# A change to a kernel

A Trainium2 kernel in raw Bass. Each change is traced through the code before it is run; then its result is given, and at the end why.

## The inputs

The reference program's inputs, by name, type and shape:

~~~text
L0_attn_a_x: float32 [4, 1024, 256]
L0_attn_a_norm_w: float32 [256]
L0_attn_a_in_proj_w: float32 [1024, 256]
L0_attn_a_conv_w: float32 [512, 1, 4]
L0_attn_a_conv_b: float32 [512]
L0_attn_a_x_proj_w: float32 [48, 512]
L0_attn_a_dt_proj_w: float32 [512, 16]
L0_attn_a_dt_proj_b: float32 [512]
L0_attn_a_A_log: float32 [512, 16]
L0_attn_a_D_param: float32 [512]
L0_attn_a_out_proj_w: float32 [256, 512]
L0_attn_b_wq: float32 [256, 256]
L0_attn_b_wk: float32 [256, 256]
L0_attn_b_wv: float32 [256, 256]
L0_attn_b_wo: float32 [256, 256]
L0_attn_b_Aq: float32 [256, 8]
L0_attn_b_Bq: float32 [8, 256]
L0_attn_b_Av: float32 [256, 8]
L0_attn_b_Bv: float32 [8, 256]
L0_ffn_fast_b: float32 [16, 16]
L0_ffn_w_fc: float32 [1024, 256]
L0_ffn_w_proj: float32 [256, 1024]
L0_ffn_u: float32 [1024, 16]
L0_ffn_v: float32 [16, 256]
L0_ffn_gate: float32 []
L1_attn_a_W_qkv: float32 [768, 256]
L1_attn_a_b_qkv: float32 [768]
L1_attn_b_ln1_w: float32 [256]
L1_attn_b_ln1_b: float32 [256]
L1_attn_b_q_w: float32 [256, 256]
L1_attn_b_q_b: float32 [256]
L1_attn_b_k_w: float32 [256, 256]
L1_attn_b_k_b: float32 [256]
L1_attn_b_v_w: float32 [256, 256]
L1_attn_b_v_b: float32 [256]
L1_attn_b_o_w: float32 [256, 256]
L1_attn_b_o_b: float32 [256]
L1_attn_b_ln2_w: float32 [256]
L1_attn_b_ln2_b: float32 [256]
L1_attn_b_fc_w: float32 [1024, 256]
L1_attn_b_fc_b: float32 [1024]
L1_attn_b_proj_w: float32 [256, 1024]
L1_attn_b_proj_b: float32 [256]
L1_ffn_gate_w: float32 [256, 8]
L1_ffn_gate_bias: float32 [8]
L1_ffn_w_gate: float32 [8, 256, 128]
L1_ffn_w_up: float32 [8, 256, 128]
L1_ffn_w_down: float32 [8, 128, 256]
L1_ffn_sw_gate: float32 [256, 256]
L1_ffn_sw_up: float32 [256, 256]
L1_ffn_sw_down: float32 [256, 256]
~~~

## The kernel

This version passes the check below. Parts that the changes do not touch are left out, as marked.

~~~python
from contextlib import ExitStack
import numpy as np
import concourse.bass as bass
from concourse import mybir
from concourse.alu_op_type import AluOpType as ALU
F32 = mybir.dt.float32
BF16 = mybir.dt.bfloat16
ACT = mybir.ActivationFunctionType
AX = mybir.AxisListType
P = 128
B, L, D = 4, 1024, 256
T = B * L
TILES = T // P
GT = 4
G = TILES // GT
GN = GT * P
# ... lines 17 to 19 left out
HB = HID // P
class Ctx:
    def __init__(self, nc, ins, stack):
        self.nc, self.ins, self.stack, self.stage = nc, ins, stack, ""
        self.x = self.keep("x", [P, TILES * D])
        self.ident = self.keep("ident", [P, P])
        self.prepared = {}
        self.x_loaded = [nc.alloc_semaphore(f"x_loaded{i}") for i in range(3)]
    def keep(self, name, shape, dt=F32):
        return self.stack.enter_context(self.nc.sbuf_tensor(name, shape, dt))
# ... lines 30 to 33 left out
class Local:
# ... lines 35 to 37 left out
        self.stack = ExitStack().__enter__()
# ... lines 39 to 45 left out
    def sb(self, name, shape, dt=F32):
        return self.stack.enter_context(self.nc.sbuf_tensor(f"{self.stage}_{name}", shape, dt))
    def ps(self, name, shape, dt=F32):
        return self.stack.enter_context(self.nc.psum_tensor(f"{self.stage}_{name}", shape, dt))
    def sem(self, name):
        self.sems.append(self.nc.alloc_semaphore(f"{self.stage}_{name}"))
        return self.sems[-1]
# ... lines 53 to 57 left out
        self.ve = s.sb("var_eps", [P, GT])
        self.rstd = s.sb("rstd", [P, GT])
        self.half = s.sb("minus_half", [P, GT])
# ... lines 61 to 89 left out
    def normalise(self, dve, g, first=False):
        dve.wait_ge(self.rstd_ready, g + 1)
        if not first:
            dve.wait_ge(self.xn_used, g)
        for j in range(GT):
            dve.tensor_scalar(self.xn[:, j, :], self.c.x_tile(self.tile(g, j)), self.mv[:, j, 0:1],
                              self.rstd[:, j:j + 1], ALU.subtract, ALU.mult).then_inc(self.xn_ready, 1)
    def transposes(self, pe, g, first=False):
# ... lines 98 to 131 left out
    def normalise(self, dve, g, z_of, first=False):
        dve.wait_ge(self.rstd_ready, g + 1)
        for j in range(GT):
            dve.tensor_scalar(z_of(j), self.c.x_tile(self.tile(g, j)), self.mv[:, j, 0:1],
                              self.rstd[:, j:j + 1], ALU.subtract, ALU.mult).then_inc(self.z_ready, 1)
        dve.wait_ge(self.r2_ready, g + 1)
        if not first:
            dve.wait_ge(self.xn_used, g)
        for j in range(GT):
            dve.wait_ge(self.z_ready, g * GT + j + 1)
            dve.tensor_scalar(self.xn[:, j, :], z_of(j), self.r2[:, j:j + 1], None, ALU.mult).then_inc(self.xn_ready, 1)
# ... lines 143 to 149 left out
RING = 4
# ... lines 151 to 157 left out
def stage_mamba(c):
    nc = c.nc
    bc = nc.dram_tensor("mamba_bc", (2 * NS, T), F32, kind="Internal").ap()
# ... lines 161 to 192 left out
        def sem(n):
            return S[n]
# ... lines 195 to 211 left out
                    sp.dma_start(dst, src).then_inc(sem("loaded"), 16)
# ... lines 213 to 307 left out
                pe.wait_ge(sem("loaded"), 16 * 7)
# ... lines 309 to 445 left out
                act.wait_ge(sem("loaded"), 16 * 7)
# ... lines 447 to 511 left out
                dve.wait_ge(sem("loaded"), 16 * 7)
# ... lines 513 to 528 left out
def prepare_ffn(c):
# ... lines 530 to 534 left out
    with Local(c, "ffnprep") as s:
# ... lines 536 to 538 left out
        half = s.sb("half", [P, HB + KD])
# ... lines 540 to 551 left out
        loaded, small_loaded = s.sem("loaded"), s.sem("small_loaded")
        step, uf_ready, uf_scaled = s.sem("step"), s.sem("uf_ready"), s.sem("uf_scaled")
        tern_ready, tr_ready, tr_used = s.sem("tern_ready"), s.sem("tr_ready"), s.sem("tr_used")
        diag_ready, scale_filled = s.sem("diag_ready"), s.sem("scale_filled")
        rows = [(wfc[:, b, :], hi[:, b, 0:D], D) for b in range(HB)] + \
# ... lines 557 to 793 left out
AH, AD = 16, 16
PARTS = 6
KS = PARTS * AD
KM = KS + 2
Q_TILES = L // P
HG = 4
QUADS = AH // HG
VP = 32
BLOCKS = 2 * QUADS
# ... lines 803 to 811 left out
def stage_attn(c):
    nc = c.nc
    with Local(c, "attn") as s:
# ... lines 815 to 827 left out
        qT = s.sb("qT", [KM, 2, AH, 512], BF16)
        kT = s.sb("kT", [KM, AH, L], BF16)
        v = s.sb("v", [P, Q_TILES, AH, AD])
        vh = s.sb("vh", [P, 2, HG, Q_TILES, VP])
# ... lines 832 to 838 left out
        rec = s.sb("rec", [P, 2, GT, HG])
# ... lines 840 to 845 left out
        def sem(n):
            return S[n]
# ... lines 848 to 860 left out
        for step in range(-LEAD, KSTEPS + 3):
# ... lines 862 to 873 left out
        RING = items
        with nc.Block() as block:
# ... lines 876 to 879 left out
                    sp.dma_start(w[:, :, i * D:(i + 1) * D], c.ins[n].rearrange("(k p) n -> p k n", p=P)).then_inc(sem("loaded"), 16)
                sp.dma_start(wo[:, :, :], c.ins["attn_wo"].rearrange("(k p) n -> p k n", p=P)).then_inc(sem("loaded"), 16)
                for i, n in enumerate("qv"):
                    sp.dma_start(loraA[:, i, :], c.ins[f"attn_A{n}T"]).then_inc(sem("loaded"), 16)
                    sp.dma_start(loraB[:, i, :], c.ins[f"attn_B{n}"]).then_inc(sem("loaded"), 16)
# ... lines 885 to 892 left out
            def _(pe):
# ... lines 894 to 943 left out
                def values(b, step):
                    n, first, last = block_of(step)
                    half, q = n % 2, n // 2
                    kt, at, size = STEPS[step % PER]
                    pe.wait_ge(sem("exp_ready"), b * (KSTEPS * HG) + step * HG + HG + START["exp_ready"])
                    if first:
                        pe.wait_ge(sem("vh_ready"), b * QUADS + q + 1 + START["vh_ready"])
                        pe.wait_ge(sem("ov_ready"), b * BLOCKS + n + 1)
                    for j in range(HG):
                        mm = pe.matmul(banks[j * VP:(j + 1) * VP, 6 + half, at - half * 512:at - half * 512 + size],
                                       vh[:, q % 2, j, kt, :], probs[step % 2][:, j, 0:size], start=first, stop=last,
                                       skip_group_check=True)
                    mm.then_inc(sem("pv_done"), 1)
# ... lines 957 to 961 left out
                def turn(b, n):
                    at_ring = slot(b, ("turn", n))
                    pe.wait_ge(sem("ov_ready"), b * BLOCKS + n + 1 + START["ov_ready"])
                    for t in range(GT):
                        mm = pe.transpose(banks[:, at_ring, t * P:(t + 1) * P],
                                          ov[:, n % 2 * 512 + t * P:n % 2 * 512 + (t + 1) * P], c.ident[:, :])
                    mm.then_inc(sem("ring_filled"), 1)
                def heads(b):
# ... lines 970 to 983 left out
                pe.sem_inc(sem("pv_done"), START["pv_done"])
                pe.wait_ge(sem("loaded"), 16 * 10)
# ... lines 986 to 994 left out
                    pe.wait_ge(sem("ov_ready"), b * BLOCKS + START["ov_ready"])
# ... lines 996 to 1053 left out
                        pool.wait_ge(sem("pv_done"), b * KSTEPS + (q - 1) * PER + START["pv_done"])
# ... lines 1055 to 1065 left out
            def _(act):
                def evac(b, t, i):
                    act.wait_ge(sem("stT_filled"), (b * Q_TILES + t) * 4 + i + 1)
                    rows = KS if i < 2 else KM
                    heads8 = slice(i % 2 * 8, i % 2 * 8 + 8)
                    if i < 2:
                        dst = qT[0:rows, t // GT, heads8, t % GT * P:(t % GT + 1) * P]
                    else:
                        dst = kT[0:rows, heads8, t * P:(t + 1) * P]
# ... lines 1075 to 1088 left out
                        act.wait_ge(sem("pv_done"), b * KSTEPS + step - 1 + START["pv_done"])
                    act.activation(probs[step % 2][:, j, 0:size], banks[:, SLOTS + (step * HG + j) % SLOTS, 0:size], ACT.Exp, scale=AD ** -0.5)\
                       .then_inc(sem("exp_ready"), 1)
                def copy_sums(b, n):
                    act.wait_ge(sem("pv_done"), b * KSTEPS + starts(n + 1) + START["pv_done"])
                    turned = AT["turn", n - 2] if n >= 2 else AT["turn", n + BLOCKS - 2] - RING
                    act.wait_ge(sem("ring_used"), b * RING + turned + 1 + START["ring_used"])
                    act.copy(ov[:, n % 2 * 512:(n % 2 + 1) * 512], banks[:, 6 + n % 2, :]).then_inc(sem("ov_ready"), 1)
                def heads(b):
                    for step in range(KSTEPS + 2):
                        for j in range(HG):
                            if step < KSTEPS:
                                exps(b, step, j)
                        for n in range(BLOCKS):
                            if step == starts(n + 1) + 1:
                                copy_sums(b, n)
                for n in ("evac_act", "exp_ready", "oT_ready", "ov_ready"):
                    act.sem_inc(sem(n), START[n])
                act.wait_ge(sem("loaded"), 16 * 10)
# ... lines 1108 to 1130 left out
            def _(dve):
                def rotate(b, t):
# ... lines 1133 to 1136 left out
                    qk = banks[:, at, :].rearrange("p (h d) -> p h d", d=AD)
# ... lines 1138 to 1141 left out
                    for e in range(2):
                        last = dve.tensor_tensor(rb2[:, :, :, e], qk2[:, :, :, 1 - e],
# ... lines 1144 to 1171 left out
                def block_max(b, n):
                    half, N0 = n % 2, b * BLOCKS + n
# ... lines 1174 to 1185 left out
                def normalise(b, n):
                    q, half, item = n // 2, n % 2, AT["turn", n]
                    dve.wait_ge(sem("ring_filled"), b * RING + item + 1)
                    oo = banks[:, item % SLOTS, :].rearrange("p (t j d) -> p t j d", j=HG, d=VP)
                    dve.reciprocal(rec[:, half, :, :], oo[:, :, :, AD]).then_inc(sem("rec_ready"), 1)
                    dve.wait_ge(sem("rec_ready"), b * BLOCKS + n + 1)
                    dve.tensor_tensor(o[:, half * GT:half * GT + GT, q * (HG * AD):(q + 1) * (HG * AD)].rearrange("p t (j d) -> p t j d", d=AD),
                                      oo[:, :, :, 0:AD], rec[:, half, :, :].unsqueeze(3).to_broadcast((P, GT, HG, AD)), ALU.mult)\
                       .then_inc(sem("ring_used"), 1)
                def heads(b):
# ... lines 1196 to 1214 left out
                dve.wait_ge(sem("loaded"), 16 * 10)
# ... lines 1216 to 1245 left out
NH, HDIM = 16, 16
SEQ = B
LIN_SCALE = HDIM ** -0.5 * SEQ ** -0.5
def stage_lin(c):
    nc = c.nc
    with Local(c, "lin") as s:
# ... lines 1252 to 1254 left out
        qkv = s.sb("qkv", [P, 2, SEQ, 3, D])
        score = s.sb("score", [P, SEQ, SEQ * NH])
        qk = s.sb("qk", [P, 2, SEQ * D])
# ... lines 1258 to 1260 left out
        loaded, qkv_filled, qkv_copied, biased = s.sem("loaded"), s.sem("qkv_filled"), s.sem("qkv_copied"), s.sem("biased")
# ... lines 1262 to 1264 left out
        def walk(engine, one):
            one(0, 0, False, True, True)
            with engine.Fori(0, (G - 4) // 2) as m:
                one(m * 2 + 1, 1, True, True, True)
                one(m * 2 + 2, 0, True, True, True)
            one(G - 3, 1, True, True, True)
            one(G - 2, 0, True, True, False)
            one(G - 1, 1, True, False, False)
        x4 = c.x[:, :].rearrange("p (q n) -> p q n", q=SEQ)
        with nc.Block() as block:
# ... lines 1275 to 1347 left out
            def _(dve):
                def scores(g, slot, first=False):
# ... lines 1350 to 1361 left out
                def products(g, slot, first=False):
# ... lines 1363 to 1365 left out
                    for q in range(SEQ):
                        for t in range(SEQ):
                            last = dve.tensor_tensor(pv[:, q, t * D:(t + 1) * D].rearrange("p (h d) -> p h d", d=HDIM),
# ... lines 1369 to 1396 left out
SB_ = 2
ROUTED_SCALE = 2.5
TOP_K = 2
SLOT_TILES = T * TOP_K // P + E
ROW = D + 1
# ... lines 1402 to 1410 left out
def prepare_moe(c):
    return {"we": c.keep("moe_we", [P, E, WE]), "ws": c.keep("moe_ws", [P, KD, 2, SB_, P]), "wsd": c.keep("moe_wsd", [P, SB_, D]),
# ... lines 1413 to 1415 left out
            "xd": {n: c.nc.dram_tensor(f"moe_slots_{n}", (SLOT_TILES * P, ROW), F32, kind="Internal").ap() for n in ("moe1", "moe2")},
            "yd": c.nc.dram_tensor("moe_rows", (TOP_K * T, D), F32, kind="Internal").ap(),
            "loaded": c.nc.alloc_semaphore("moe_loaded"), "pad_loaded": c.nc.alloc_semaphore("moe_pad_loaded"),
            "xd_padded": c.nc.alloc_semaphore("moe_xd_padded")}
MOE_LOADS = 4 * KD + 8
def load_moe_weights(c, sp):
# ... lines 1422 to 1433 left out
    sp.dma_start(w["order"][:, :], c.ins["moe_order"].to_broadcast((P, E))).then_inc(w["loaded"], 16)
    sp.dma_start(w["count"][:, :, :], c.ins["moe_count"]).then_inc(w["loaded"], 16)
    sp.dma_start(w["ids"][:, :, :], c.ins["moe_ids"]).then_inc(w["loaded"], 16)
    sp.dma_start(w["starts"][:, :], c.ins["moe_starts"].to_broadcast((P, SLOT_TILES))).then_inc(w["loaded"], 16)
    sp.wait_ge(w["pad_loaded"], 16)
    for n in ("moe1", "moe2"):
        sp.dma_start(w["xd"][n].rearrange("(n p) d -> p n d", p=P),
                     w["pad"][:, :].unsqueeze(1).to_broadcast((P, SLOT_TILES, ROW))).then_inc(w["xd_padded"], 16)
def stage_moe(c, name, out=None):
# ... lines 1443 to 1447 left out
    with Local(c, name) as s:
        st = s.sb("bn_stats", [P, TILES, 6])
        mv = s.sb("moments", [P, TILES, 2])
        ve = s.sb("var_eps", [P, TILES])
        rstd = s.sb("rstd", [P, TILES])
        half = s.sb("minus_half", [P, GT])
        eps = s.sb("eps", [P, GT])
        xr = s.sb("rows", [P, TILES, ROW])
# ... lines 1456 to 1460 left out
        tmp = s.sb("masked", [P, TILES, E])
# ... lines 1462 to 1472 left out
        slot = s.sb("slot", [P, E, TILES])
# ... lines 1474 to 1477 left out
        which = s.sb("which", [1, SLOT_TILES])
# ... lines 1479 to 1501 left out
        first_added, both_added, stored = s.sem("first_added"), s.sem("both_added"), s.sem("stored")
        def xT_at(k, at, n):
            return xT[:, k * T + at:k * T + at + n]
        with ExitStack() as banks:
            def ps(n, shape):
                return banks.enter_context(nc.psum_tensor(f"{name}_{n}", shape, F32))
# ... lines 1508 to 1514 left out
            with nc.Block() as block:
                @block.sync
                def _(sp):
                    def load(i):
                        sp.dma_start(xg[:, i % XRING, :], xd[i * P:(i + 1) * P, :]).then_inc(xg_loaded[i % XRING], 16)
# ... lines 1520 to 1531 left out
                    if out is not None:
                        for g in range(G):
                            b, v = g // 2, g % 2
                            sp.wait_ge(both_added, g * GT + GT)
                            sp.dma_start(out[b, v * GN:(v + 1) * GN, :].rearrange("(n p) d -> p n d", p=P),
                                         c.x[:, g * GT * D:(g + 1) * GT * D].rearrange("p (n d) -> p n d", d=D)).then_inc(stored, 16)
                        sp.wait_ge(stored, 16 * G)
                @block.gpsimd
                def _(pool):
                    pool.memset(half[:, :], -0.5).then_inc(half_ready, 1)
                    pool.memset(eps[:, :], EPS).then_inc(half_ready, 1)
                    pool.wait_ge(half_ready, 2)
                    for g in range(G):
                        at = slice(g * GT, (g + 1) * GT)
                        pool.wait_ge(moments_ready, g * GT + GT)
                        pool.tensor_tensor(ve[:, at], mv[:, at, 1], eps[:, :], ALU.add).then_inc(eps_added, 1)
                        pool.wait_ge(eps_added, g + 1)
                        pool.tensor_tensor(rstd[:, at], ve[:, at], half[:, :], ALU.pow).then_inc(rstd_ready, 1)
# ... lines 1550 to 1570 left out
                def _(pe):
# ... lines 1572 to 1587 left out
                    def up(n):
                        g, b, to = n // SB_, n % SB_, units[n % 2]
# ... lines 1590 to 1641 left out
                    def h_T(rnd, r):
                        pe.wait_ge(h2_ready, rnd * XRING + r + 1)
                        pe.transpose(htp[r % 2], h2[:, r % 2, :], c.ident[:, :]).then_inc(hT_filled, 1)
# ... lines 1645 to 1656 left out
                    def round_(rnd, first=False, last=False):
                        up_at, down_at = weights_at(rnd)
                        for r in range(XRING):
                            if r < XRING - 1:
                                rows_T(rnd, r + 1)
                            elif not last:
                                rows_T(rnd + 1, 0)
                            gate_up(rnd, r, up_at[r])
                            if not (first and r < 1):
                                h_T(rnd if r >= 1 else rnd - 1, (r - 1) % XRING)
                            if not (first and r < Y_LAG):
                                rows_down(rnd if r >= Y_LAG else rnd - 1, (r - Y_LAG) % XRING, down_at[r], first)
# ... lines 1669 to 1678 left out
                def _(act):
                    def copy_out(g):
                        act.wait_ge(tr_ready, g + 1)
                        for k in range(KD):
                            act.copy(xT_at(k, g * GN, GN), trp[:, k, :]).then_inc(xT_ready, 1)
# ... lines 1684 to 1694 left out
                    def rows_T(rnd, r):
                        act.wait_ge(xgT_filled, rnd * XRING + r + 1)
                        act.copy(xgT[:, r % 2, :], xgp[r % 2]).then_inc(xgT_ready, 1)
# ... lines 1698 to 1700 left out
                    def round_(rnd, last=False):
                        for r in range(XRING):
                            if r < XRING - 1:
                                rows_T(rnd, r + 1)
                            elif not last:
                                rows_T(rnd + 1, 0)
                            rows_silu(rnd, r)
# ... lines 1708 to 1712 left out
                def _(dve):
# ... lines 1714 to 1725 left out
                    def normalise(g):
                        dve.wait_ge(rstd_ready, g + 1)
                        for t in range(g * GT, (g + 1) * GT):
                            dve.tensor_scalar(xr[:, t, 0:D], c.x_tile(t), mv[:, t, 0:1], rstd[:, t:t + 1], ALU.subtract,
                                              ALU.mult).then_inc(xn_ready, 1)
# ... lines 1731 to 1788 left out
                    def table():
# ... lines 1790 to 1796 left out
                        for to, src in ((tab[:, 0:ROUNDS, 0, :], by_round), (tab[:, 0:ROUNDS, 1, Y_LAG:], by_round[:, :, 0:XRING - Y_LAG]),
                                        (tab[:, 1:ROUNDS + 1, 1, 0:Y_LAG], by_round[:, :, XRING - Y_LAG:])):
                            dve.tensor_scalar(to, src, -1.0, float(WE), ALU.add, ALU.mult).then_inc(tab_ready, 1)
# ... lines 1800 to 1841 left out
                    def round_(rnd, first=False, second=False):
                        for r in range(XRING):
                            rows_h(rnd, r)
                            if not (first and r < 1):
                                rows_hT(rnd if r >= 1 else rnd - 1, (r - 1) % XRING)
                            if not (first and r < Y_LAG):
                                rows_y(rnd if r >= Y_LAG else rnd - 1, (r - Y_LAG) % XRING, first or (second and r < Y_LAG))
# ... lines 1849 to 1863 left out
                            dve.wait_ge(first_added, t + 1)
                            dve.scalar_tensor_tensor(c.x_tile(t), xr[:, t, 0:D], w[:, 1, t:t + 1], c.x_tile(t), ALU.mult,
                                                     ALU.add).then_inc(both_added, 1)
MH, MD = 16, 16
# ... lines 1868 to 1876 stand in the diff
        w0 = s.sb("w0", [P, KD, 3 * D])
        w = s.sb("w", [P, KD, 3 * D])
        b0 = s.sb("b0", [P, 3 * D])
        bias = s.sb("bias", [P, 3 * D])
        ln = s.sb("ln", [P, KD, 4])
        qkv = s.sb("qkv", [P, GT, 3 * D])
        low = s.sb("low", [P, GT, 2 * D])
        expo = s.sb("expo", [P, GT, 2 * D])
        qp = s.ps("qp", [P, 2, 1024])
        loaded, w_ready, biasp_ready, bias_ready = s.sem("loaded"), s.sem("w_ready"), s.sem("biasp_ready"), s.sem("bias_ready")
        qkv_filled, qkv_biased, low_ready, exp_ready, qkv_ready = (s.sem("qkv_filled"), s.sem("qkv_biased"), s.sem("low_ready"),
                                                                   s.sem("exp_ready"), s.sem("qkv_ready"))
        with nc.Block() as block:
            @block.sync
            def _(sp):
                sp.dma_start(w0[:, :, :], c.ins["mix_wT"].rearrange("(k p) n -> p k n", p=P)).then_inc(loaded, 16)
                sp.dma_start(b0[:, :], c.ins["mix_b"].to_broadcast((P, 3 * D))).then_inc(loaded, 16)
# ... lines 1894 to 1903 stand in the diff
                    pe.wait_ge(norm.xT_ready, g * KD + KD)
                    for j in range(GT):
                        if not (first and j < 2):
                            pe.wait_ge(qkv_biased, g * GT + j - 1)
# ... lines 1908 to 1913 left out
                for n, size in ((0, 512), (512, 256)):
                    for k in range(KD):
                        mm = pe.matmul(qp[:, 0, n:n + size], ln[:, k, 1:2].to_broadcast((P, P)), w0[:, k, n:n + size],
# ... lines 1917 to 1922 left out
                with pe.Fori(1, G) as g:
                    norm.transposes(pe, g)
                    project(g)
            @block.gpsimd
            def _(pool):
# ... lines 1928 to 1935 stand in the diff
            def _(act):
                def exps(g, first=False):
                    for j in range(GT):
                        act.wait_ge(low_ready, g * GT + j + 1)
                        if not first:
                            act.wait_ge(qkv_ready, g * GT - GT + j + 1)
                        act.activation(expo[:, j, :], low[:, j, :], ACT.Exp).then_inc(exp_ready, 1)
                norm.copy_out(act, 0)
                exps(0, first=True)
                with act.Fori(1, G) as g:
                    norm.copy_out(act, g, qkv_filled, g * GT)
# ... lines 1947 to 1967 stand in the diff
                dve.wait_ge(loaded, 48)
                for k in range(KD):
                    dve.tensor_scalar(w[:, k, :], w0[:, k, :], ln[:, k, 0:1], None, ALU.mult).then_inc(w_ready, 1)
                norm.normalise(dve, 0, z_tiles(0), first=True)
# ... lines 1972 to 1975 left out
                norm.normalise(dve, 1, z_tiles(1))
                take(0, first=True)
                elu(0)
                with dve.Fori(1, G - 1) as g:
                    norm.moments(dve, g + 1)
                    norm.normalise(dve, g + 1, z_tiles(g + 1))
# ... lines 1982 to 1985 left out
def load_finish_weights(c, sp, fw):
    for dst, src in ((fw["wo"][:, :, :], c.ins["mix_oT"].rearrange("(k p) n -> p k n", p=P)),
                     (fw["ob"][:, :], c.ins["mix_ob"].to_broadcast((P, D))),
                     (fw["ln"][:, :, :], c.ins["mix_ln"].rearrange("(k p) n -> p k n", p=P)),
                     (fw["fc"][:, :, :], c.ins["mix_fcT"].rearrange("(k p) n -> p k n", p=P)),
                     (fw["fcb0"][:, :], c.ins["mix_fcb"]),
# ... lines 1992 to 2155 stand in the diff
        norm = Norm(c, s)
        za, xT, trp = s.sb("za", [P, GT, D]), norm.xT, norm.trp
        ot = s.sb("ot", [P, GT, D])
        oT = s.sb("oT", [P, KD, GN])
        wo, ob, ln, fc, fcb0, wp, pb, loaded = (fw[n] for n in ("wo", "ob", "ln", "fc", "fcb0", "wp", "pb", "loaded"))
        fcb = s.sb("fcb", [P, HB])
        h = s.sb("h", [P, HB, GN])
        hp = s.ps("hp", [P, 4, GN])
        yp = s.ps("yp", [P, GT, D])
# ... lines 2165 to 2171 left out
        with nc.Block() as block:
            @block.sync
            def _(sp):
                def load(g, first=False):
                    if not first:
                        sp.wait_ge(ot_used, g)
                    sp.dma_start(ot[:, :, :], scr_o[bass.ds(g * GN, GN), :].rearrange("(j p) d -> p j d", p=P)).then_inc(o_loaded, 16)
# ... lines 2179 to 2188 left out
            def _(pe):
                def turn(g, first=False):
                    pe.wait_ge(o_loaded, g * 16 + 16)
                    if not first:
                        pe.wait_ge(norm.xT_ready, g * KD)
                    for k in range(KD):
                        for j in range(GT):
                            mm = pe.transpose(trp[:, k, j * P:(j + 1) * P], ot[:, j, k * P:(k + 1) * P], c.ident[:, :])
                    mm.then_inc(ot_used, 1)
# ... lines 2198 to 2252 left out
            def _(act):
                def turned(g, first=False):
                    act.wait_ge(ot_used, g + 1)
                    if not first:
                        act.wait_ge(a_ready, g)
                    for k in range(KD):
                        act.copy(oT[:, k, :], trp[:, k, :]).then_inc(oT_ready, 1)
# ... lines 2260 to 2278 left out
            def _(dve):
                def attend(g, first=False):
# ... lines 2281 to 2283 left out
                    for i in range(2):
                        dve.tensor_tensor(flat(za[:, 2 * i:2 * i + 2, :]), flat(yp[:, 2 * i:2 * i + 2, :]),
                                          z[:, bass.ds(g * GT * D + i * 2 * D, 2 * D)], ALU.add).then_inc(za_step, 1)
# ... lines 2287 to 2304 left out
                def add(g):
# ... lines 2306 to 2308 left out
                    dve.tensor_tensor(xg3, xg3, pb[:, :].unsqueeze(1).to_broadcast((P, GT, D)), ALU.add).then_inc(xb_ready, 1)
# ... lines 2310 to 2320 left out
                add(0)
                with dve.Fori(1, G - 1) as g:
                    attend(g + 1)
                    add(g)
# ... lines 2325 to 2342 stand in the diff
        @block.sync
        def _(sp):
            def load(q, at, n):
                sp.dma_start(c.x[:, (q * 8 + at) * D:(q * 8 + at + n) * D].rearrange("p (n d) -> p n d", d=D),
                             x_in[q, at * P:(at + n) * P, :].rearrange("(n p) d -> p n d", p=P))\
                  .then_inc(c.x_loaded[0 if (q, at) == (0, 0) else 1], 16)
            load(0, 0, GT)
            sp.dma_start(c.ident[:, :], ident_in).then_inc(c.x_loaded[2], 16)
            load(0, GT, GT)
            for q in range(1, B):
                load(q, 0, 2 * GT)
def build(nc, ins, out):
    with ExitStack() as stack:
        c = Ctx(nc, ins, stack)
# ... lines 2357 to 2384 left out
def host_layouts(a):
    def t(w):
        return np.ascontiguousarray(np.swapaxes(np.asarray(w), -1, -2))
# ... lines 2388 to 2398 left out
    chan = np.concatenate([m["conv_w"].reshape(-1, 4), m["conv_b"][:, None], m["dt_proj_b"][:, None], m["D_param"][:, None]], axis=1)
    out["mb_chan"] = chan.reshape(4, P, 7).transpose(1, 0, 2)
    out["mb_alog"] = m["A_log"].reshape(4, P, 16).transpose(1, 0, 2)
# ... lines 2402 to 2404 left out
    for n in ("wq", "wk", "wv", "wo", "Bq", "Bv"):
        out["attn_" + n] = np.asarray(a["L0_attn_b_" + n])
    out["attn_AqT"], out["attn_AvT"] = t(a["L0_attn_b_Aq"]), t(a["L0_attn_b_Av"])
    out["lin_wT"] = t(np.asarray(a["L1_attn_a_W_qkv"]).reshape(16, 3, 16, D).transpose(1, 0, 2, 3).reshape(3 * D, D))
    out["lin_b"] = np.asarray(a["L1_attn_a_b_qkv"]).reshape(16, 3, 16).transpose(1, 0, 2).reshape(1, 3 * D)
    out["gate_w"] = np.asarray(a["L1_ffn_gate_w"])
    out["gate_bias"] = np.asarray(a["L1_ffn_gate_bias"]).reshape(1, -1)
    for n in ("w_gate", "w_up", "w_down", "sw_gate", "sw_up", "sw_down"):
# ... lines 2413 to 2420 stand in the diff
    out["mix_fcT"] = t(m["fc_w"])
    out["mix_fcb"] = t(m["fc_b"].reshape(HB, P))
    out["mix_pT"] = t(m["proj_w"])
    out["mix_pb"] = m["proj_b"].reshape(1, D)
    return out
def kernel(**inputs):
# ... lines 2427 to 2430 left out
    for name, a in {**host_layouts(inputs), **host_constants()}.items():
        a = np.ascontiguousarray(a)
# ... lines 2433 to 2438 left out
~~~

## The check

Each version is built for the chip and then run in the instruction-level simulator with its race detector on. The run must end, and the outputs must be finite and agree with the reference within bounds. A version can fail by a data race, a semaphore race, a deadlock, NaN or inf, wrong values, a read of memory that it has not written, or a refusal by the build. The simulator fills memory that was never written with NaN and refuses most reads of bytes that still belong to an earlier tile.

## Change 1, to the kernel above

~~~diff
--- before.py
+++ after.py
@@ -1868,9 +1868,12 @@
 SET = P // MH
 SETS = GN // SET
 QUAD = 4
-STACK = P // MD
 HALF = SETS // 2
-def mix_project(c, z, scr, stored, qz, cleared):
+HEADW = 3 * MD
+STRIP = 32
+QUADS_M = 4
+PER_ROUND = QUAD * QUADS_M
+def mix_project(c, z, scr, stored, rows, cleared):
     nc = c.nc
     with Local(c, "mixA") as s:
         norm = TwiceNorm(c, s)
@@ -1894,10 +1897,8 @@
                 sp.dma_start(ln[:, :, :], c.ins["mix_ln"].rearrange("(k p) n -> p k n", p=P)).then_inc(loaded, 16)
                 with sp.Fori(0, G) as g:
                     sp.wait_ge(qkv_ready, g * GT + GT)
-                    for i in range(3):
-                        sp.dma_start(scr[i, bass.ds(g * GN, GN), :].rearrange("(j p) d -> p j d", p=P),
-                                     qkv[:, :, i * D:(i + 1) * D]).then_inc(stored, 16)
-                sp.wait_ge(stored, 48 * G)
+                    sp.dma_start(scr[bass.ds(g * GN, GN), :].rearrange("(j p) d -> p j d", p=P), qkv[:, :, :]).then_inc(stored, 16)
+                sp.wait_ge(stored, 16 * G)
             @block.tensor
             def _(pe):
                 def project(g, first=False):
@@ -1928,8 +1929,11 @@
                 norm.pool_prologue(pool)
                 norm.power(pool, 0)
                 norm.power(pool, 1)
-                for slot in range(2):
-                    pool.memset(qz[:, slot, :, :, :].rearrange("p a i n -> p (a i n)"), 0.0).then_inc(cleared, 1)
+                qk, v = rows
+                pool.memset(qk[:, :, :].rearrange("p i n -> p (i n)"), 0.0).then_inc(cleared, 1)
+                pool.memset(v[:, :, :, :].rearrange("p i a n -> p (i a n)"), 0.0).then_inc(cleared, 1)
+                pool.wait_ge(cleared, 2)
+                pool.memset(v[:, :, :, MD:MD + 1].rearrange("p i a n -> p (i a n)"), 1.0).then_inc(cleared, 1)
                 with pool.Fori(2, G) as g:
                     norm.power(pool, g)
             @block.scalar
@@ -1947,21 +1951,23 @@
                     exps(g)
             @block.vector
             def _(dve):
+                def heads(t, j, width):
+                    return t[:, j, :].rearrange("p (h n) -> p h n", n=width)
                 def take(g, first=False):
                     if not first:
-                        dve.wait_ge(stored, g * 48)
+                        dve.wait_ge(stored, g * 16)
                         dve.wait_ge(exp_ready, g * GT)
                     for j in range(GT):
                         dve.wait_ge(qkv_filled, g * GT + j + 1)
                         dve.tensor_tensor(qkv[:, j, :], qp[:, j % 2, 0:3 * D], bias[:, :], ALU.add).then_inc(qkv_biased, 1)
                     for j in range(GT):
                         dve.wait_ge(qkv_biased, g * GT + j + 1)
-                        dve.tensor_scalar(low[:, j, :], qkv[:, j, 0:2 * D], 0.0, None, ALU.min).then_inc(low_ready, 1)
+                        dve.tensor_scalar(heads(low, j, 2 * MD), heads(qkv, j, HEADW)[:, :, 0:2 * MD], 0.0, None, ALU.min).then_inc(low_ready, 1)
                 def elu(g):
                     for j in range(GT):
                         dve.wait_ge(exp_ready, g * GT + j + 1)
-                        dve.scalar_tensor_tensor(qkv[:, j, 0:2 * D], qkv[:, j, 0:2 * D], 0.0, expo[:, j, :], ALU.max,
-                                                 ALU.add).then_inc(qkv_ready, 1)
+                        qk = heads(qkv, j, HEADW)[:, :, 0:2 * MD]
+                        dve.scalar_tensor_tensor(qk, qk, 0.0, heads(expo, j, 2 * MD), ALU.max, ALU.add).then_inc(qkv_ready, 1)
                 def z_tiles(g):
                     return lambda j: z[:, bass.ds((g * GT + j) * D, D)]
                 norm.moments(dve, 0)
@@ -1992,164 +1998,173 @@
                      (fw["wp"][:, :, :], c.ins["mix_pT"].rearrange("(b p) n -> p b n", p=P)),
                      (fw["pb"][:, :], c.ins["mix_pb"].to_broadcast((P, D)))):
         sp.dma_start(dst, src).then_inc(fw["loaded"], 16)
-def mix_heads(c, scr, scr_o, stored_o, qz, cleared, fw):
+def mix_heads(c, scr, scr_o, stored_o, rows, cleared, fw):
     nc = c.nc
+    qk, v = rows
     with Local(c, "mixB") as s:
         NHALF = T // SET // HALF
-        kh = s.sb("kh", [P, 2, HALF, MD])
-        vh = s.sb("vh", [P, 2, HALF, MD])
-        ve = s.sb("v_one", [P, 2, HALF, MD + 1])
+        ROUNDS_M = 2 * NHALF
         mask = s.sb("mask", [P, P])
-        kT = s.sb("kT", [P, 2, HALF // STACK, P])
-        qT = s.sb("qT", [P, 2, QUAD, P])
-        sm = s.sb("sm", [P, 2, QUAD, P])
-        rec = s.sb("rec", [P, 2, HALF])
+        kT = s.sb("kT", [P, 2, QUADS_M, P])
+        qT = s.sb("qT", [P, 2, QUADS_M, P])
+        sm = s.sb("sm", [P, 2, QUAD, QUADS_M, P])
+        ovT = s.sb("ovT", [P, 2, QUADS_M, P])
+        rec = s.sb("rec", [P, 2, PER_ROUND])
         oh = s.sb("oh", [P, 2, HALF, MD])
-        ktp = s.ps("ktp", [P, HALF // STACK, P])
-        qtp = s.ps("qtp", [P, 2, QUAD, P])
-        sp_ = s.ps("sp", [P, 2, QUAD, P])
-        op = s.ps("op", [P, 2, 512])
-        OB = 16
-        QH = HALF // QUAD
+        ktp = s.ps("ktp", [P, QUADS_M, P])
+        qtp = s.ps("qtp", [P, QUADS_M, P])
+        sp_ = s.ps("sp", [P, QUAD, QUADS_M, P])
+        ovp = s.ps("ovp", [P, QUADS_M, P])
+        op = s.ps("op", [P, PER_ROUND, STRIP])
         mask_loaded = s.sem("mask_loaded")
         loaded = [s.sem("loaded_even"), s.sem("loaded_odd")]
-        v_ready, kt_filled, kt_ready = s.sem("v_ready"), s.sem("kt_filled"), s.sem("kt_ready")
-        qt_filled, qt_ready, s_filled, s_ready = s.sem("qt_filled"), s.sem("qt_ready"), s.sem("s_filled"), s.sem("s_ready")
-        pv_done, rec_ready, o_ready = s.sem("pv_done"), s.sem("rec_ready"), s.sem("o_ready")
-        LOAD = 16 * (HALF // STACK + 2)
-        def in_dram(which, n):
-            return which[bass.ds(n * HALF * SET, HALF * SET), :].rearrange("(a t) (h d) -> (t h) a d", t=SET, d=MD)
+        kt_filled, kt_ready, qt_filled, qt_ready = s.sem("kt_filled"), s.sem("kt_ready"), s.sem("qt_filled"), s.sem("qt_ready")
+        s_filled, s_ready, ov_filled, ov_ready = s.sem("s_filled"), s.sem("s_ready"), s.sem("ov_filled"), s.sem("ov_ready")
+        o_filled, rec_ready, o_ready = s.sem("o_filled"), s.sem("rec_ready"), s.sem("o_ready")
+        def sets_of(i):
+            i = i % 4
+            return i // 2, (i % 2) * PER_ROUND
+        def walk(engine, one):
+            for i in range(4):
+                one(0, i, first=True)
+            with engine.Fori(1, NHALF // 2 - 1) as m:
+                for i in range(4):
+                    one(m, i)
+            for i in range(4):
+                one(NHALF // 2 - 1, i, last=True)
         with nc.Block() as block:
             @block.sync
             def _(sp):
                 def load(n, slot, first=False):
                     if not first:
-                        sp.wait_ge(qt_filled, (n - 1) * QH)
-                        sp.wait_ge(v_ready, n - 1)
-                    for a in range(HALF // STACK):
-                        src = scr[0, bass.ds(n * HALF * SET + a * STACK * SET, STACK * SET), :]
-                        src = src.rearrange("(a t) (h d) -> (t h) a d", t=SET, d=MD)
-                        dst = qz[:, slot, a, :, :].rearrange("p i n -> p (i n)")[:, 0:STACK * P]
-                        sp.dma_start(diagonal(dst), src).then_inc(loaded[slot], 16)
-                    sp.dma_start(kh[:, slot, :, :], in_dram(scr[1], n)).then_inc(loaded[slot], 16)
-                    sp.dma_start(vh[:, slot, :, :], in_dram(scr[2], n)).then_inc(loaded[slot], 16)
-                def diagonal(block_):
-                    step = P + MD
-                    whole = block_
-                    ap = whole[:, 0:(STACK - 1) * step + MD]
-                    return bass.AP(tensor=ap.tensor, offset=ap.offset, ap=[list(ap.ap[0]), [step, STACK], [1, MD]])
+                        sp.wait_ge(ov_filled, n * 2 - 2)
+                    src = scr[bass.ds(n * HALF * SET, HALF * SET), :].rearrange("(a t) (h e) -> (t h) a e", t=SET, e=HEADW)
+                    sp.dma_start(qk[:, slot, 0:HALF * STRIP].rearrange("p (a e) -> p a e", e=STRIP), src[:, :, 0:2 * MD]).then_inc(loaded[slot], 16)
+                    sp.dma_start(v[:, slot, :, 0:MD], src[:, :, 2 * MD:HEADW]).then_inc(loaded[slot], 16)
                 def store(n, slot):
                     sp.wait_ge(o_ready, n * 2 + 2)
-                    sp.dma_start(in_dram(scr_o, n), oh[:, slot, :, :]).then_inc(stored_o, 16)
+                    dst = scr_o[bass.ds(n * HALF * SET, HALF * SET), :].rearrange("(a t) (h d) -> (t h) a d", t=SET, d=MD)
+                    sp.dma_start(dst, oh[:, slot, :, :]).then_inc(stored_o[slot], 16)
                 sp.dma_start(mask[:, :], c.ins["token_mask"]).then_inc(mask_loaded, 16)
-                sp.wait_ge(cleared, 2)
+                sp.wait_ge(cleared, 3)
                 load(0, 0, first=True)
                 load(1, 1, first=True)
                 load_finish_weights(c, sp, fw)
                 with sp.Fori(0, NHALF // 2 - 1) as m:
                     for slot in range(2):
+                        load(m * 2 + slot + 2, slot)
                         store(m * 2 + slot, slot)
-                        load(m * 2 + slot + 2, slot)
                 store(NHALF - 2, 0)
                 store(NHALF - 1, 1)
-                sp.wait_ge(stored_o, 16 * NHALF)
+                for slot in range(2):
+                    sp.wait_ge(stored_o[slot], 8 * NHALF)
             @block.tensor
             def _(pe):
-                def queries(n, slot, i, first=False):
-                    if not (first and i < 2):
-                        pe.wait_ge(qt_ready, n * QH + i - 1)
-                    for m in range(QUAD):
-                        at = QUAD * i + m
-                        mm = pe.transpose(qtp[:, i % 2, m, :], qz[:, slot, at // STACK, at % STACK, :], c.ident[:, :])
-                    mm.then_inc(qt_filled, 1)
-                def half(n, slot, first=False):
-                    pe.wait_ge(loaded[slot], (n - slot) * (LOAD // 2) + LOAD)
-                    if not first:
-                        pe.wait_ge(kt_ready, n)
-                    for a in range(HALF // STACK):
-                        mm = pe.transpose(ktp[:, a, :], kh[:, slot, a * STACK:(a + 1) * STACK, :].rearrange("p a d -> p (a d)"),
-                                          c.ident[:, :])
-                    mm.then_inc(kt_filled, 1)
-                    queries(n, slot, 0, first)
-                    queries(n, slot, 1, first)
-                    for i in range(QH + 1):
-                        if i < QH:
-                            if i == 0:
-                                pe.wait_ge(kt_ready, n + 1)
-                            pe.wait_ge(qt_ready, n * QH + i + 1)
-                            if not (first and i < 2):
-                                pe.wait_ge(s_ready, n * QH + i - 1)
-                            pe.matmul(sp_[:, i % 2, :, :].rearrange("p m n -> p (m n)"), kT[:, slot, i * QUAD // STACK, :],
-                                      qT[:, i % 2, :, :].rearrange("p m n -> p (m n)"), start=True,
-                                      stop=True).then_inc(s_filled, 1)
-                            if i + 2 < QH:
-                                queries(n, slot, i + 2)
-                        if i > 0:
-                            q = i - 1
-                            pe.wait_ge(s_ready, n * QH + q + 1)
-                            if q == 0:
-                                pe.wait_ge(v_ready, n + 1)
-                            if q % (QH // 2) == 0 and not first:
-                                pe.wait_ge(o_ready, n * 2 - 1 + q // (QH // 2))
-                            for m in range(QUAD):
-                                at = QUAD * q + m
-                                mm = pe.matmul(op[:, at // OB, (at % OB) * (MD + 1):(at % OB + 1) * (MD + 1)],
-                                               sm[:, q % 2, m, :], ve[:, slot, at, :], start=True, stop=True)
-                            mm.then_inc(pv_done, 1)
-                half(0, 0, first=True)
-                half(1, 1)
-                with pe.Fori(1, NHALF // 2) as m:
-                    half(m * 2, 0)
-                    half(m * 2 + 1, 1)
+                def turn(m, i, first=False):
+                    slot, at = sets_of(i)
+                    r = m * 4 + i
+                    pe.wait_ge(loaded[slot], (m + i // 4) * 32 + 32)
+                    for to, col, filled, ready in ((ktp, MD, kt_filled, kt_ready), (qtp, 0, qt_filled, qt_ready)):
+                        if not (first and i == 0):
+                            pe.wait_ge(ready, r)
+                        for q in range(QUADS_M):
+                            mm = pe.transpose(to[:, q, :], qk[:, slot, (at + QUAD * q) * STRIP + col:(at + QUAD * q) * STRIP + col + P], c.ident[:, :])
+                        mm.then_inc(filled, 1)
+                def scores(m, i, first=False):
+                    r = m * 4 + i
+                    pe.wait_ge(kt_ready, r + 1)
+                    pe.wait_ge(qt_ready, r + 1)
+                    if not (first and i == 0):
+                        pe.wait_ge(s_ready, r * QUAD)
+                    for q in range(QUADS_M):
+                        for j in range(QUAD):
+                            mm = pe.matmul(sp_[:, j, q, :], kT[j * STRIP:j * STRIP + MD, i % 2, q, :],
+                                           qT[j * STRIP:j * STRIP + MD, i % 2, q, :], start=True, stop=True)
+                    mm.then_inc(s_filled, 1)
+                def values(m, i, first=False):
+                    slot, at = sets_of(i)
+                    r = m * 4 + i
+                    pe.wait_ge(s_ready, (r + 1) * QUAD)
+                    if not (first and i == 0):
+                        pe.wait_ge(ov_ready, r)
+                    for q in range(QUADS_M):
+                        for j in range(QUAD):
+                            mm = pe.matmul(ovp[j * STRIP:(j + 1) * STRIP, q, :], v[:, slot, at + QUAD * q + j, :],
+                                           sm[:, i % 2, j, q, :], start=True, stop=True)
+                    mm.then_inc(ov_filled, 1)
+                def turn_back(m, i, first=False):
+                    r = m * 4 + i
+                    pe.wait_ge(ov_ready, r + 1)
+                    if not (first and i == 0):
+                        pe.wait_ge(o_ready, r)
+                    for q in range(QUADS_M):
+                        mm = pe.transpose(op[:, QUAD * q:QUAD * (q + 1), :].rearrange("p a n -> p (a n)"), ovT[:, i % 2, q, :], c.ident[:, :])
+                    mm.then_inc(o_filled, 1)
+                def round_(m, i, first=False, last=False):
+                    scores(m, i, first)
+                    before = not (first and i == 0)
+                    if before:
+                        values(m, i - 1, first)
+                    if not (last and i == 3):
+                        turn(m, i + 1)
+                    if before:
+                        turn_back(m, i - 1, first)
+                turn(0, 0, first=True)
+                walk(pe, round_)
+                values(NHALF // 2 - 1, 3)
+                turn_back(NHALF // 2 - 1, 3)
             @block.scalar
             def _(act):
-                def half(n, slot, first=False):
-                    act.wait_ge(kt_filled, n + 1)
-                    act.copy(kT[:, slot, :, :].rearrange("p a n -> p (a n)"),
-                             ktp[:, :, :].rearrange("p a n -> p (a n)")).then_inc(kt_ready, 1)
-                    for i in range(QH):
-                        act.wait_ge(qt_filled, n * QH + i + 1)
+                def turned(m, i, first=False):
+                    r = m * 4 + i
+                    for to, frm, filled, ready in ((kT, ktp, kt_filled, kt_ready), (qT, qtp, qt_filled, qt_ready)):
+                        act.wait_ge(filled, r + 1)
                         if not (first and i < 2):
-                            act.wait_ge(s_filled, n * QH + i - 1)
-                        act.copy(qT[:, i % 2, :, :].rearrange("p m n -> p (m n)"),
-                                 qtp[:, i % 2, :, :].rearrange("p m n -> p (m n)")).then_inc(qt_ready, 1)
-                half(0, 0, first=True)
-                half(1, 1)
-                with act.Fori(1, NHALF // 2) as m:
-                    half(m * 2, 0)
-                    half(m * 2 + 1, 1)
+                            act.wait_ge(s_filled, r - 1)
+                        act.copy(to[:, i % 2, :, :].rearrange("p q n -> p (q n)"),
+                                 frm[:, :, :].rearrange("p q n -> p (q n)")).then_inc(ready, 1)
+                def values(m, i, first=False):
+                    r = m * 4 + i
+                    act.wait_ge(ov_filled, r + 1)
+                    if not (first and i < 2):
+                        act.wait_ge(o_filled, r - 1)
+                    act.copy(ovT[:, i % 2, :, :].rearrange("p q n -> p (q n)"),
+                             ovp[:, :, :].rearrange("p q n -> p (q n)")).then_inc(ov_ready, 1)
+                def round_(m, i, first=False, last=False):
+                    if not (first and i == 0):
+                        values(m, i - 1, first)
+                    if not (last and i == 3):
+                        turned(m, i + 1, first)
+                turned(0, 0, first=True)
+                walk(act, round_)
+                values(NHALF // 2 - 1, 3)
             @block.vector
             def _(dve):
-                def normalise(n, slot, i, early):
-                    dve.wait_ge(pv_done, n * QH + (i + 1) * (QH // 2))
-                    if i == 0 and not early:
-                        dve.wait_ge(stored_o, (n - 1) * 16)
-                    o = op[:, i, 0:OB * (MD + 1)].rearrange("p (a d) -> p a d", d=MD + 1)
-                    dve.reciprocal(rec[:, slot, i * OB:(i + 1) * OB], o[:, :, MD]).then_inc(rec_ready, 1)
-                    dve.wait_ge(rec_ready, n * 2 + i + 1)
-                    dve.tensor_tensor(oh[:, slot, i * OB:(i + 1) * OB, :], o[:, :, 0:MD],
-                                      rec[:, slot, i * OB:(i + 1) * OB].unsqueeze(2).to_broadcast((P, OB, MD)),
-                                      ALU.mult).then_inc(o_ready, 1)
-                def half(n, slot, first=False, early=False):
-                    dve.wait_ge(loaded[slot], (n - slot) * (LOAD // 2) + LOAD)
-                    dve.tensor_copy(ve[:, slot, :, 0:MD], vh[:, slot, :, :]).then_inc(v_ready, 1)
-                    for i in range(QH):
-                        dve.wait_ge(s_filled, n * QH + i + 1)
-                        if i >= 2 and i - 2 == QH // 2 - 1:
-                            normalise(n, slot, 0, early)
-                        if not (first and i < 2):
-                            dve.wait_ge(pv_done, n * QH + i - 1)
-                        dve.tensor_tensor(sm[:, i % 2, :, :], sp_[:, i % 2, :, :],
-                                          mask[:, :].unsqueeze(1).to_broadcast((P, QUAD, P)), ALU.mult).then_inc(s_ready, 1)
-                    normalise(n, slot, 1, early)
-                for slot in range(2):
-                    last = dve.memset(ve[:, slot, :, MD:MD + 1], 1.0)
+                def masked(m, i, first=False):
+                    r = m * 4 + i
+                    dve.wait_ge(s_filled, r + 1)
+                    if not (first and i < 2):
+                        dve.wait_ge(ov_filled, r - 1)
+                    for j in range(QUAD):
+                        dve.tensor_tensor(sm[:, i % 2, j, :, :], sp_[:, j, :, :],
+                                          mask[:, :].unsqueeze(1).to_broadcast((P, QUADS_M, P)), ALU.mult).then_inc(s_ready, 1)
+                def normalise(m, i, first=False):
+                    slot, at = sets_of(i)
+                    r = m * 4 + i
+                    dve.wait_ge(o_filled, r + 1)
+                    if i % 2 == 0 and not first:
+                        dve.wait_ge(stored_o[slot], (m + i // 4) * 16)
+                    dve.reciprocal(rec[:, i % 2, :], op[:, :, MD]).then_inc(rec_ready, 1)
+                    dve.wait_ge(rec_ready, r + 1)
+                    dve.tensor_tensor(oh[:, slot, at:at + PER_ROUND, :], op[:, :, 0:MD],
+                                      rec[:, i % 2, :].unsqueeze(2).to_broadcast((P, PER_ROUND, MD)), ALU.mult).then_inc(o_ready, 1)
+                def round_(m, i, first=False, last=False):
+                    masked(m, i, first)
+                    if not (first and i == 0):
+                        normalise(m, i - 1, first)
                 dve.wait_ge(mask_loaded, 16)
-                half(0, 0, first=True, early=True)
-                half(1, 1, early=True)
-                with dve.Fori(1, NHALF // 2) as m:
-                    half(m * 2, 0)
-                    half(m * 2 + 1, 1)
+                walk(dve, round_)
+                normalise(NHALF // 2 - 1, 3)
 def mix_finish(c, z, scr_o, fw):
     nc = c.nc
     with Local(c, "mixC") as s:
@@ -2325,18 +2340,18 @@
                 add(G - 1)
 def stage_mix(c):
     nc = c.nc
-    scr = nc.dram_tensor("mix_qkv", (3, T, D), F32, kind="Internal").ap()
+    scr = nc.dram_tensor("mix_qkv", (T, 3 * D), F32, kind="Internal").ap()
     scr_o = nc.dram_tensor("mix_out", (T, D), F32, kind="Internal").ap()
     with Local(c, "mix") as s:
         z = s.sb("z", [P, TILES * D])
-        stored, stored_o = s.sem("stored"), s.sem("stored_o")
-        qz, cleared = s.sb("qz", [P, 2, HALF // STACK, STACK, P]), s.sem("cleared")
-        mix_project(c, z, scr, stored, qz, cleared)
+        stored, stored_o = s.sem("stored"), [s.sem("stored_even"), s.sem("stored_odd")]
+        rows, cleared = (s.sb("qk", [P, 2, HALF * STRIP + MD]), s.sb("v", [P, 2, HALF, STRIP])), s.sem("cleared")
+        mix_project(c, z, scr, stored, rows, cleared)
         with Local(c, "mixW") as s2:
             fw = {"wo": s2.sb("wo", [P, KD, D]), "ob": s2.sb("ob", [P, D]), "ln": s2.sb("ln", [P, KD, 4]),
                   "fc": s2.sb("fc", [P, KD, HID]), "fcb0": s2.sb("fcb0", [P, HB]), "wp": s2.sb("wp", [P, HB, D]),
                   "pb": s2.sb("pb", [P, D]), "loaded": s2.sem("loaded")}
-            mix_heads(c, scr, scr_o, stored_o, qz, cleared, fw)
+            mix_heads(c, scr, scr_o, stored_o, rows, cleared, fw)
             mix_finish(c, z, scr_o, fw)
 def load_x(c, x_in, ident_in):
     with c.nc.Block() as block:
@@ -2413,8 +2428,8 @@
         out[n] = np.asarray(a["L1_ffn_" + n])
     m = {n: np.asarray(a["L1_attn_b_" + n]) for n in
          ("ln1_w", "ln1_b", "q_w", "q_b", "k_w", "k_b", "v_w", "v_b", "o_w", "o_b", "ln2_w", "ln2_b", "fc_w", "fc_b", "proj_w", "proj_b")}
-    out["mix_wT"] = t(np.concatenate([m["q_w"], m["k_w"], m["v_w"]], axis=0))
-    out["mix_b"] = np.concatenate([m["q_b"], m["k_b"], m["v_b"]]).reshape(1, 3 * D)
+    out["mix_wT"] = t(np.stack([m[n].reshape(MH, MD, D) for n in ("q_w", "k_w", "v_w")], axis=1).reshape(3 * D, D))
+    out["mix_b"] = np.stack([m[n].reshape(MH, MD) for n in ("q_b", "k_b", "v_b")], axis=1).reshape(1, 3 * D)
     out["mix_ln"] = np.stack([m["ln1_w"], m["ln1_b"], m["ln2_w"], m["ln2_b"]], axis=1)
     out["mix_oT"] = t(m["o_w"])
     out["mix_ob"] = m["o_b"].reshape(1, D)
~~~

### Trace

1. Hunks in order.
 - Constants: `STACK` goes. `HEADW`=48, `STRIP`=32, `QUADS_M`=4 and `PER_ROUND`=16 come. SET=8, HALF=32.
 - mixA sync: one DMA per group of `qkv` into `scr`, with `stored` at 16 per group.
 - mixA pool: memsets of `qk` and `v`, and a ones column; `cleared` goes to 3.
 - mixA vector: the q/k columns are addressed per head, 32 out of every 48; `take` waits `g * 16`.
 - `mix_heads` is rewritten. SBUF: `kT`, `qT`, `sm`, `ovT`, `rec`, `oh`. PSUM: `ktp`, `qtp`, `sp_`, `ovp`, `op`. Semaphores are counted per round, and `walk` drives three engines.
 - `stage_mix`: `scr` is (T, 768), `stored_o` becomes a pair, and `rows` replaces `qz`.
 - Host: weights and bias are interleaved as head, (q,k,v), 16.

2. Layout. The host stack gives (16,3,16,D), so output column h*48 + {0,16,32} + d holds q, k, v. `heads(qkv, j, HEADW)[:, :, 0:2 * MD]` is [P,16,32], matching `heads(low, j, 32)` over 512 columns and `heads(expo, j, 32)`. `exps` treats `low` flat into `expo`, so the order is kept. The v columns stay without elu. The bias goes through the same columns of `w0` and `b0`.

3. Can `qkv` be overwritten during its store? Group g's store raises `stored` to 16(g+1), and `take(g)` waits `g * 16`, so all earlier stores have landed. Store g waits `qkv_ready`, which comes after `take(g)`, so one DMA at most is in flight on this semaphore. The last wait, `16 * G`, is 8 stores.

4. Memsets. `qk` is 2*1040 wide and both slots are cleared. `v` is zeroed, then `pool.wait_ge(cleared, 2)` orders the ones memset after it. Sync waits `cleared` 3 before its first load. The view `v[:, :, :, MD:MD + 1].rearrange("p i a n -> p (i a n)")` groups a (step 32) with n (step 1, count 1). Is that group expressible? The addresses are uniform with step 32 over 64 elements, since i has step 1024 = 32*32. Whether the builder's rearrange ignores a count-1 dim is not printed. The pattern is legal in itself, so this stays a residual doubt.

5. Loads. In `src`, t has step 768 and h has step 48 with count 16, and 16*48=768, so (t h) is one partition dim of 128. The destination `qk[:, slot, 0:1024]` is viewed (a e) with e=32, and `v[:, slot, :, 0:MD]` leaves columns 16..31 alone. Each load adds 32 to `loaded[slot]`. `turn(m, i)` waits `(m + i // 4) * 32 + 32`: m=0,i=0 gives 32; m=0,i=4 gives 64 on slot 0 (half 2); m=6,i=4 gives 256 (8th load). Can two loads on one slot mix? Load n waits `ov_filled` 2n-2, i.e. round 2n-3 done, and that round's `turn` had waited for load n-2. Only one is in flight per slot. The same value covers the reads of `v` and, by program order of TensorE (matmuls complete in order), of `qk`.

6. Bounds of the k transpose: the last start is 28*32+16=912, +128=1040, exactly the width. Columns 1024..1039 were memset to 0, so no NaN enters. Rows j*32..+15 of `ktp` then hold k of set j, and in `qtp` with col 0 they hold q of set j.

7. Scores: `kT[j * STRIP:j * STRIP + MD, ...]` has K=16 starting at 0/32/64/96, M=128, N=128. Four row tiles run concurrently. Do two of them share a bank? `sp_` is [P,4,4,128], so j selects 2 KiB: row tile j writes bank j only, for all q. This meets the rule of the Trainium skill's PSUM page on row tiles. Every matmul is start and stop, so cleared bits harm no partial sum.

8. Values: lhsT `v[:, slot, set, :]` is [128,32], and the output is at partitions 32j..32j+31 of `ovp`. These are column tiles of one bank, on disjoint quadrants, which is allowed. Rows are 16 values, the sum, and 15 zeros. `turn_back` gives op[query, 4q+j, 0:32], and `oh[:, slot, at:at + PER_ROUND]` uses the same set order. `sm[:, i%2, j, q]` matches `sp_[:, j, q]`.

9. Space. PSUM: ktp 1, qtp 1, sp_ 4, ovp 1, op 1 = 8 banks. `mix_finish` takes hp 4, yp 2 and the `trp` of KD x 512 at 2, also 8, so nothing persistent holds one. SBUF: out go 32768+4096+4096+4352+4096+256 = 49664 bytes; in come 8320+8192+16384+4096+128 = 37120. It shrinks.

10. TensorE/ScalarE handshakes. Round r on TensorE is scores(r), values(r-1), turn(r+1), turn_back(r-1). turn(r+1) waits `kt_ready`, `qt_ready` ≥ r+1, so copy r has emptied the single `ktp`/`qtp`. ScalarE copy r waits `s_filled` ≥ r-1, so scores(r-2), the last reader of kT[r%2], is finished. For m=0, i=0,1 it skips; at i=2 it waits 1; for i=4 (parity 0) it waits 3. values(r) waits `ov_ready` ≥ r; the ScalarE copy of `ovp` waits `o_filled` ≥ r-1 for ovT[r%2]. These hold.

11. Negative index at m=1, i=0: values(1, -1) gives `sets_of(-1)` = slot 1, at 16; r=3, parity 1. That is round 3 exactly, with `s_ready` 16 and `ov_ready` 3. The tail calls use (7,3), r=31. `walk` covers m=0, 1..6, 7: 32 rounds.

12. VectorE. masked(r) waits `s_filled` r+1 and `ov_filled` r-1, freeing sm[r%2]. scores(r+1) waits `s_ready` 4(r+1), after all four masks, so no bank conflict on `sp_`. normalise(r) waits `o_filled` r+1, and reciprocal to multiply is closed by `rec_ready` r+1. turn_back(r+1) waits `o_ready` r+1. Is `rec[:, i % 2]` rewritten too early at r+2? `o_filled` r+3 implies `o_ready` ≥ r+2, so the old reader is done. `oh`: at i=0 it waits `stored_o[0]` ≥ 16m, at i=2 `stored_o[1]` ≥ 16m; m stores on that slot are just those earlier. Odd i falls under the same wait.

13. Is there a cycle through sync? Iteration m: load(2m+2) needs `ov_filled` 4m+2, reached in round 4m+2. turn(4m+4), which needs this load, comes in round 4m+3. store(2m) needs `o_ready` 4m+2, met by VectorE's round 4m+2. load(2m+3) needs `ov_filled` 4m+4 in round 4m+4; turn(4m+6) comes in round 4m+5. normalise(4m+4) in round 4m+5 needs store(2m), already issued. No cycle. Final waits are `8 * NHALF`=128 per slot for 8 stores.

14. Removed waits: `v_ready` and the `kh`/`vh`/`ve` chain go with their buffers; v is read straight after `loaded`. Sync's former `qt_filled` wait is replaced by the later `ov_filled`. Whether `STACK` is used in unprinted lines cannot be seen.

15. Weighing: no fault is found. The riskiest new access is the four row tiles of scores, closed by `sp_[:, j, q, :]` giving each its own bank. The k transpose past the last set is closed by the 1040 width and its memset. What remains is a build refusal at the count-1 grouping of step 4. The forecast is a pass.

Verdict before the run: it passes the check (chance of passing: 81 in 100).

### Result

The version passed the check. It also gave the right result on a Trainium2 chip.

## Why change 1 passed

A near version failed with a semaphore race:

~~~text
SemaphoreRace: DVE (I-22894) waits for semaphore $107 mix_stored_o >= 224, which can be met by SP (I-21932) (incremented it to 224) and also by SP (I-21936) (incremented it to 240): on hardware the wait may pass after either.
~~~

From that version to this one:

~~~diff
--- before.py
+++ after.py
@@ -2045,5 +2045,5 @@
                     sp.wait_ge(o_ready, n * 2 + 2)
                     dst = scr_o[bass.ds(n * HALF * SET, HALF * SET), :].rearrange("(a t) (h d) -> (t h) a d", t=SET, d=MD)
-                    sp.dma_start(dst, oh[:, slot, :, :]).then_inc(stored_o, 16)
+                    sp.dma_start(dst, oh[:, slot, :, :]).then_inc(stored_o[slot], 16)
                 sp.dma_start(mask[:, :], c.ins["token_mask"]).then_inc(mask_loaded, 16)
                 sp.wait_ge(cleared, 3)
@@ -2057,5 +2057,6 @@
                 store(NHALF - 2, 0)
                 store(NHALF - 1, 1)
-                sp.wait_ge(stored_o, 16 * NHALF)
+                for slot in range(2):
+                    sp.wait_ge(stored_o[slot], 8 * NHALF)
             @block.tensor
             def _(pe):
@@ -2153,5 +2154,5 @@
                     dve.wait_ge(o_filled, r + 1)
                     if i % 2 == 0 and not first:
-                        dve.wait_ge(stored_o, (m * 2 + i // 2 - 1) * 16)
+                        dve.wait_ge(stored_o[slot], (m + i // 4) * 16)
                     dve.reciprocal(rec[:, i % 2, :], op[:, :, MD]).then_inc(rec_ready, 1)
                     dve.wait_ge(rec_ready, r + 1)
@@ -2344,5 +2345,5 @@
     with Local(c, "mix") as s:
         z = s.sb("z", [P, TILES * D])
-        stored, stored_o = s.sem("stored"), s.sem("stored_o")
+        stored, stored_o = s.sem("stored"), [s.sem("stored_even"), s.sem("stored_odd")]
         rows, cleared = (s.sb("qk", [P, 2, HALF * STRIP + MD]), s.sb("v", [P, 2, HALF, STRIP])), s.sem("cleared")
         mix_project(c, z, scr, stored, rows, cleared)
~~~

The easiest place to break was the reuse of `oh` while its stores to `scr_o` are in flight. In the near version both slots' stores incremented one `stored_o`. Its wait `(m * 2 + i // 2 - 1) * 16` gives 224 at m=7, i=2, meant as "stores 0 to 13 have landed". Store 14 needs only `sp.wait_ge(o_ready, n * 2 + 2)`, that is 30, which VectorE has already given before it reaches that wait, in the `normalise` of round 30. Stores 13 and 14 can then be in flight together. These are likely the increments to 224 and 240 that the message names. The Trainium skill's DMA page gives the rule: engines finish independently, so two DMAs sharing a semaphore can fill the count before the earlier one has landed.

The passing version uses `.then_inc(stored_o[slot], 16)` and `dve.wait_ge(stored_o[slot], (m + i // 4) * 16)`. At m=7, i=2 the wait is 112 on the odd semaphore: stores 1, 3, ..., 13, seven of them. Store 15, the next on that semaphore, needs `o_ready` 32, which VectorE can give only after this wait. No later increment can therefore meet it. The final waits of `8 * NHALF`, 128, take eight stores each.

The trace in hindsight. The forecast was right. Step 12 decided it for the stores: 16m on the slot's own semaphore, "m stores on that slot are just those earlier". It did not spell out that the next store of the slot must wait for `o_ready` beyond this wait, nor that a shared semaphore would mix adjacent slots; steps 3 and 5 made the one-in-flight argument for `stored` and for the loads, but it was not made for `stored_o`. The result settles step 4's doubt about the count-1 grouping and step 14's about `STACK` in unprinted lines: the build accepted both. The chip run was right too. Step 9's two banks for `trp` rested on left-out lines.

To carry over. When DMAs from alternating buffer slots signal completion, check for each wait whether the next DMA on that same semaphore can be issued before the wait passes; if it can, and its increment is not ordered after the increments that the wait counts either, as with the shared `stored_o`, the count does not prove which transfer landed.
